# LayerNorm statistics on the Vector engine: one bn_stats per pair of rows, and the shorter batch chain that reads its output

A Trainium2 kernel in raw Bass, reviewed for correctness before it was run.

## The reference

~~~python
import numpy as np
import jax
import jax.numpy as jnp
def _softmax(x, axis=-1):
    return jax.nn.softmax(x, axis=axis)
def _gelu(x):
    return jax.nn.gelu(x, approximate=True)
def _silu(x):
    return jax.nn.silu(x)
def _sigmoid(x):
    return jax.nn.sigmoid(x)
def _layernorm(x, axis=-1, eps=1e-05):
    m = jnp.mean(x, axis=axis, keepdims=True)
    v = jnp.var(x, axis=axis, keepdims=True)
    return (x - m) / jnp.sqrt(v + eps)
def _scatter_add(tgt, idx, src, axis=0):
    return tgt.at[idx].add(src)
def _segment_sum(src, seg, n):
    return jax.ops.segment_sum(src, seg, n)
kernel_name = 'mk_gnn_preln_d2_gnn_r64_f84491'
def setup_inputs(seed: int=0):
    np.random.seed(seed)
    _w = jnp.asarray
    def _rec_inputs():
        import jax
        import jax.numpy as jnp
        _gk = jax.random.key(seed)
        x = -0.0001006 + 1 * jax.random.normal(jax.random.fold_in(_gk, 1), (100000, 96), jnp.float32)
        src = jax.random.randint(jax.random.fold_in(_gk, 2), (50000,), 0, 100000, jnp.int32)
        dst = jnp.minimum((100000 * jax.random.uniform(jax.random.fold_in(_gk, 3), (50000,)) ** 2.0).astype(jnp.int32), 99999)
        _o = jnp.argsort(dst, stable=True)
        src = src[_o]
        dst = dst[_o]
        edge_attr_96 = 5.93493e-05 + 1.00006 * jax.random.normal(jax.random.fold_in(_gk, 11), (50000, 96), jnp.float32)
        return (x, src, dst, edge_attr_96)
    x, src, dst, edge_attr_96 = _rec_inputs()
    def _L0_gnn_setup():
        import jax, jax.numpy as jnp
        import numpy as np
        N_NODES = 50000
        N_EDGES = 12500
        D = 96
        LN_EPS = 1e-05
        def _layer(h, src, dst, norm, n_nodes, W, b, g, be):
            h = h @ W
            msg = h[src] * norm[:, None]
            h = jax.ops.segment_sum(msg, dst, num_segments=n_nodes) + b
            h = jnp.tanh(h)
            mu = jnp.mean(h, axis=-1, keepdims=True)
            var = jnp.mean(jnp.square(h - mu), axis=-1, keepdims=True)
            h = (h - mu) * jax.lax.rsqrt(var + LN_EPS)
            return h * g + be
        key = jax.random.key(seed)
        ks = jax.random.split(key, 4)
        x = jax.random.normal(ks[0], (N_NODES, D), dtype=jnp.float32)
        edge_index = jax.random.randint(ks[1], (2, N_EDGES), 0, N_NODES, dtype=jnp.int64)
        scale = 1.0 / np.sqrt(D)
        W0 = jax.random.normal(ks[2], (D, D), dtype=jnp.float32) * scale
        W1 = jax.random.normal(ks[3], (D, D), dtype=jnp.float32) * scale
        b0 = jnp.zeros((D,), jnp.float32)
        b1 = jnp.zeros((D,), jnp.float32)
        g0 = jnp.ones((D,), jnp.float32)
        g1 = jnp.ones((D,), jnp.float32)
        be0 = jnp.zeros((D,), jnp.float32)
        be1 = jnp.zeros((D,), jnp.float32)
        return {'x': x, 'edge_index': edge_index, 'W0': W0, 'b0': b0, 'g0': g0, 'be0': be0, 'W1': W1, 'b1': b1, 'g1': g1, 'be1': be1}
    _L0_gnn_all = _L0_gnn_setup()
    _L0_gnn_in = {k: v for k, v in _L0_gnn_all.items() if k in ('W0', 'b0', 'g0', 'be0', 'W1', 'b1', 'g1', 'be1')}
    del _L0_gnn_all
    def _L1_gnn_setup():
        import jax, jax.numpy as jnp
        import numpy as np
        N_NODES = 50000
        N_EDGES = 12500
        DIM = 96
        key = jax.random.key(seed)
        k = jax.random.split(key, 6)
        x = jax.random.normal(k[0], (N_NODES, DIM), dtype=jnp.float32)
        edge_index = jax.random.randint(k[1], (2, N_EDGES), 0, N_NODES, dtype=jnp.int64)
        edge_attr = jax.random.normal(k[2], (N_EDGES, DIM), dtype=jnp.float32)
        scale = 1.0 / np.sqrt(DIM)
        W1 = jax.random.normal(k[3], (DIM, DIM), dtype=jnp.float32) * scale
        b1 = jnp.zeros((DIM,), dtype=jnp.float32)
        W2 = jax.random.normal(k[4], (DIM, DIM), dtype=jnp.float32) * scale
        b2 = jnp.zeros((DIM,), dtype=jnp.float32)
        return {'x': x, 'edge_index': edge_index, 'edge_attr': edge_attr, 'W1': W1, 'b1': b1, 'W2': W2, 'b2': b2}
    _L1_gnn_all = _L1_gnn_setup()
    _L1_gnn_in = {k: v for k, v in _L1_gnn_all.items() if k in ('W1', 'b1', 'W2', 'b2')}
    del _L1_gnn_all
    return {'x': x, 'src': src, 'dst': dst, 'edge_attr_96': edge_attr_96, 'L0_gnn_W0': _L0_gnn_in['W0'], 'L0_gnn_b0': _L0_gnn_in['b0'], 'L0_gnn_g0': _L0_gnn_in['g0'], 'L0_gnn_be0': _L0_gnn_in['be0'], 'L0_gnn_W1': _L0_gnn_in['W1'], 'L0_gnn_b1': _L0_gnn_in['b1'], 'L0_gnn_g1': _L0_gnn_in['g1'], 'L0_gnn_be1': _L0_gnn_in['be1'], 'L1_gnn_W1': _L1_gnn_in['W1'], 'L1_gnn_b1': _L1_gnn_in['b1'], 'L1_gnn_W2': _L1_gnn_in['W2'], 'L1_gnn_b2': _L1_gnn_in['b2']}
def reference(x, src, dst, edge_attr_96, L0_gnn_W0, L0_gnn_b0, L0_gnn_g0, L0_gnn_be0, L0_gnn_W1, L0_gnn_b1, L0_gnn_g1, L0_gnn_be1, L1_gnn_W1, L1_gnn_b1, L1_gnn_W2, L1_gnn_b2):
    import jax
    import jax.numpy as jnp
    def _L0_gnn_ref(x, edge_index, W0, b0, g0, be0, W1, b1, g1, be1):
        import jax, jax.numpy as jnp
        import numpy as np
        N_NODES = 50000
        N_EDGES = 12500
        D = 96
        LN_EPS = 1e-05
        def _layer(h, src, dst, norm, n_nodes, W, b, g, be):
            h = h @ W
            msg = h[src] * norm[:, None]
            h = jax.ops.segment_sum(msg, dst, num_segments=n_nodes) + b
            h = jnp.tanh(h)
            mu = jnp.mean(h, axis=-1, keepdims=True)
            var = jnp.mean(jnp.square(h - mu), axis=-1, keepdims=True)
            h = (h - mu) * jax.lax.rsqrt(var + LN_EPS)
            return h * g + be
        n = x.shape[0]
        loops = jnp.arange(n, dtype=edge_index.dtype)
        src = jnp.concatenate([edge_index[0], loops])
        dst = jnp.concatenate([edge_index[1], loops])
        deg = jax.ops.segment_sum(jnp.ones(src.shape, x.dtype), dst, num_segments=n)
        dis = jax.lax.rsqrt(deg)
        norm = dis[src] * dis[dst]
        h = _layer(x, src, dst, norm, n, W0, b0, g0, be0)
        h = _layer(h, src, dst, norm, n, W1, b1, g1, be1)
        return h
    def _L1_gnn_ref(x, edge_index, edge_attr, W1, b1, W2, b2):
        import jax, jax.numpy as jnp
        import numpy as np
        N_NODES = 50000
        N_EDGES = 12500
        DIM = 96
        src = edge_index[0]
        dst = edge_index[1]
        msg = jax.nn.relu(x[src] + edge_attr)
        aggr = jax.ops.segment_sum(msg, dst, num_segments=x.shape[0])
        h = x + aggr
        h = jax.nn.relu(h @ W1 + b1) @ W2 + b2
        return x + jax.nn.relu(h)
    edge_index = jnp.stack([src, dst])
    h = jnp.maximum(_layernorm(x, axis=-1), 0.0)
    x = x + _L0_gnn_ref(h, edge_index, L0_gnn_W0, L0_gnn_b0, L0_gnn_g0, L0_gnn_be0, L0_gnn_W1, L0_gnn_b1, L0_gnn_g1, L0_gnn_be1)
    h = jnp.maximum(_layernorm(x, axis=-1), 0.0)
    x = x + _L1_gnn_ref(h, edge_index, edge_attr_96, L1_gnn_W1, L1_gnn_b1, L1_gnn_W2, L1_gnn_b2)
    return x
_drawn_inputs = setup_inputs
def setup_inputs(seed=0):
    import zlib
    import numpy as np
    out = dict(_drawn_inputs(seed))
    spreads = {'L0_gnn_b0': (0.0, 0.1),
     'L0_gnn_g0': (1.0, 0.2),
     'L0_gnn_be0': (0.0, 0.1),
     'L0_gnn_b1': (0.0, 0.1),
     'L0_gnn_g1': (1.0, 0.2),
     'L0_gnn_be1': (0.0, 0.1),
     'L1_gnn_b1': (0.0, 0.388),
     'L1_gnn_b2': (0.0, 0.1)}
    factors = {}
    for name, (base, spread) in spreads.items():
        noise = np.random.default_rng([zlib.crc32(name.encode()), seed]).standard_normal(out[name].shape)
        drawn = base * np.exp(spread * noise) if base else spread * noise
        out[name] = jnp.asarray(drawn.astype(out[name].dtype))
    for name, factor in factors.items():
        out[name] = (out[name] * factor).astype(out[name].dtype)
    return out
~~~

## The kernel before

This version passed the check below.

Parts that the change does not touch are left out, as marked.

~~~python
import math
from collections import deque
from contextlib import ExitStack
import concourse.bass as bass
from concourse import mybir
class Item:
    def __init__(self, at, per, c, total):
        self.at, self.per, self.c, self.total = at, per, c, total
        self.index = c if at is None else at * per + c
    def of(self, ring, passes=0):
        slot = self.c % ring
        n = self.c // ring + passes * len(range(slot, self.total, ring))
        if self.at is not None:
            n = self.at * (self.per // ring) + n if self.per != ring else self.at + n
        return slot, n
    def last(self):
        return self.at is None and self.c == self.total - 1
def run_steps(eng, per_turn, stages):
    def events(turn):
        found = []
        for order, (lag, stage, items, total, lo, hi) in enumerate(stages):
            for j in range(items):
# ... lines 23 to 121 left out
class Count:
    def __init__(self):
        self.n = 0
    def up(self, by=1):
        self.n += by
        return self.n
def gnn_kernel(nc, x, src, dst, edge_attr, w0, b0, g0, be0, w1, b1, g1, be1, mw1, mb1, mw2, mb2, out):
    fp32, fp16, bf16, i32 = mybir.dt.float32, mybir.dt.float16, mybir.dt.bfloat16, mybir.dt.int32
    f32r = mybir.dt.float32r
    ALU = mybir.AluOpType
    ACT = mybir.ActivationFunctionType
    AX = mybir.AxisListType
    ds = bass.ds
    N, D = x.shape
    E = src.shape[0]
    P, S = 128, 8
    BLOCK = P * S
    BLOCKS = -(-N // BLOCK)
    PADDED = BLOCKS * BLOCK
    TAIL_P = (N - (BLOCKS - 1) * BLOCK) // S
    U = 4
    GROUP = P * U
    GROUPS = -(-E // GROUP)
    PER_P = GROUPS * U
    TAIL_E = (E - (GROUPS - 1) * GROUP) // U
    WIDE = D + 1
    SPARE = PADDED
    COLS = BLOCKS * S
    HALF = COLS // 2
    EPS = 1e-5
    HS = S // 2 * D
    HB = BLOCK // 2
    ROOT_GUESS = 0x5F3759DF
    ROOT_OPS = 10
    HOT_V, ROWS_V = 1, 3
    COLS4 = 4 * S
    BATCHES = -(-BLOCKS // 4)
    LIN_P, LIN = 125, E // 125
    X_RING, Y_RING, HOTS, QUADS, ATTRS, ROWS_P = 10, 10, 6, 12, 5, 3
    HIGHS = 5
    CHUNK = 12
# ... lines 163 to 165 left out
    SLOTS, SUPERS, PAIRS, QUAD_N = plan.slots, len(plan.supers), len(plan.pairs), len(plan.quads)
    GROUPS4 = SLOTS // P
    CHUNKS = [(i, plan.slot_of[i] + t, min(CHUNK, plan.tiles_of[i] - t))
              for i in range(SUPERS) for t in range(0, plan.tiles_of[i], CHUNK)]
    HOT_COLS = max((plan.supers[i][1] - plan.supers[i][0]) * S * n for i, _, n in CHUNKS)
    TILES_MAX = CHUNK
    assert GROUPS4 == 4 and SUPERS <= 128 and all(plan.pairs_at) and plan.at.index(BLOCKS - 1) >= X_RING + Y_RING
    table_d, table_w = (nc.dram_tensor(n, (PADDED, w), fp32, kind="Internal").ap()
                        for n, w in (("table_d", D), ("table_w", WIDE)))
    accum_d, accum_w = (nc.dram_tensor(n, (PADDED + GROUP, w), fp32, kind="Internal").ap()
                        for n, w in (("accum_d", D), ("accum_w", WIDE)))
    tables, accums, widths = (table_d, table_w, table_d), (accum_d, accum_w, accum_d), (D, WIDE, D)
    table0, table1, table2 = (nc.dram_tensor(n, (PADDED, w), fp32, kind="Internal").ap()
                              for n, w in (("table0", D + 1), ("table1", D + 3), ("table2", D + 2)))
    skip = nc.dram_tensor("skip", (PADDED, D), fp32, kind="Internal").ap()
# ... lines 181 to 209 left out
    with ctx:
        held.append(ctx)
        def sb(name, shape, dt=fp32):
            return held[-1].enter_context(nc.sbuf_tensor(name, shape, dt))
        def sbs(name, n, shape, dt=fp32):
            return [sb(f"{name}{i}_", shape, dt) for i in range(n)]
        def sem(name):
            return held[-1].enter_context(nc.semaphore(name))
        def sems(name, n):
            return [sem(f"{name}{i}") for i in range(n)]
        in_band = sb("in_band", [1, 1], i32)
        ps = [ctx.enter_context(nc.psum_tensor(f"ps{i}", [P, 2, 512], fp32)) for i in range(4)]
        ps_turn, ps_sum, ps_out = ps[0], ps[1], (ps[2], ps[3])
        lin_in, fast_weights, dst_in, src_in = sem("lin_in"), sem("fast_weights"), sem("dst_in"), sem("src_in")
        pool_set, pe_part = sem("pool_set"), sem("pe_part")
        dve_part, chunk_ready, chunk_used, root_known, v_step = (
            sem(n) for n in ("dve_part", "chunk_ready", "chunk_used", "root_known", "v_step"))
        CLEARED, COUNTED, STARTS, W1_READY, DST_READY, SRC_READY, FITS, DEG_KNOWN, FLAGGED = range(1, 10)
        SET_ONES, SET_BOUND, SET_FILL, SET_IDENT, SET_COUNTS, SET_EMPTY, SET_BANDS = range(1, 8)
        RANKED, TURNED_W1, TURNED_DST, DEG_COUNTED, TURNED_SRC, FITS_SUMMED = range(1, 7)
        fast = ExitStack()
        with fast:
            held.append(fast)
            ident_f = sb("ident_f", [P, P])
            node_at = sb("node_at", [P, S, P])
            w0a_f, mw2a_f = sb("w0a_f", [D + 1, D]), sb("mw2a_f", [D + 1, D])
            w1a_f, w1s_f = sb("w1a_f", [D + 3, D]), sb("w1s_f", [D, D])
            turn_w1 = sb("turn_w1", [D, 2])
            g0c_f, mw1s_f, mb1s_f = sb("g0c_f", [D, 1]), sb("mw1s_f", [D, D]), sb("mb1s_f", [D, 1])
            gain1_f, shift1_f = sb("gain1_f", [P, D]), sb("shift1_f", [P, D])
            dst_of, src_of = sb("dst_of", [P, SLOTS]), sb("src_of", [P, SLOTS], i32)
            ds2 = sb("ds2", [P, COLS, 2])
            starts = sb("starts", [1, SUPERS], i32)
            x_f = sbs("x_f", X_RING, [P, S, D])
            stat_a, stat_b = sbs("stat_a", 2, [P, COLS4, 6]), sbs("stat_b", 2, [P, COLS4, 6])
            mean_a, scale_a, shift_a, var_a, rstd_a, mean_b, var_c = (
                sbs(n, 2, [P, COLS4]) for n in ("mean_a", "scale_a", "shift_a", "var_a", "rstd_a", "mean_b", "var_c"))
            diff_f, sum_f, diff2_f, neg_f, square_f, gap_f = (
                sb(n, [P, COLS4]) for n in ("diff_f", "sum_f", "diff2_f", "neg_f", "square_f", "gap_f"))
            guess_f, power_f = sb("guess_f", [P, COLS4], i32), sbs("power_f", 3, [P, COLS4], i32)
            hot = sbs("hot", HOTS, [P, S * P], f32r)
            got_f = sbs("got_f", QUADS, [P, 4 * (D + 3)])
            high_f, low_f = (sbs(n, HIGHS, [P, 4 * (D + 3)], f32r) for n in ("high_f", "low_f"))
            in_f = sbs("in_f", 4, [P, S * (D + 3)])
            z_f = sbs("z_f", 2, [P, BLOCK])
            early = ExitStack()
            with early:
                held.append(early)
                ones = sb("ones", [P, LIN])
                dst_lin, dst_linf = sb("dst_lin", [LIN_P, LIN], i32), sb("dst_linf", [LIN_P, LIN])
                below = sbs("below", 2, [LIN_P, LIN])
                counts = sb("counts", [LIN_P, SUPERS])
                bound = sb("bound", [1, SUPERS])
                dst_rows, src_rows = sb("dst_rows", [P, GROUPS4, P], i32), sb("src_rows", [P, GROUPS4, P], i32)
                dst_rowsf, src_rowsf = sb("dst_rowsf", [P, GROUPS4, P]), sb("src_rowsf", [P, GROUPS4, P])
                dst_whole = sb("dst_whole", [P, SLOTS], i32)
                part_w, high_w, low_w = (sb(n, [P, SLOTS], i32) for n in ("part_w", "high_w", "low_w"))
                part_fl, col_fl = sb("part_fl", [P, SLOTS]), sb("col_fl", [P, SLOTS])
                band_lo, band_hi = sb("band_lo", [P, SLOTS]), sb("band_hi", [P, SLOTS])
                above, within = sb("above", [P, SLOTS]), sb("within", [P, SLOTS])
                fits = sb("fits", [P, 1])
                count_p, count_c = sb("count_p", [P, P]), sb("count_c", [P, COLS])
                zeros_b = sb("zeros_b", [P, HALF], bf16)
                hot_p = sbs("hot_p", 2, [P, TILES_MAX * P], bf16)
                hot_c = sbs("hot_c", 2, [P, HOT_COLS], bf16)
# ... lines 275 to 404 left out
        def row_slabs(i, w):
            k = i % 4 * S * w
            return rows_f[i // 4 % 3][:, k:k + S * w].rearrange("p (s d) -> p s d", s=S)
        def batch_rows(n, w):
            return rows_f[n % 3][:, 0:4 * S * w].rearrange("p (c d) -> p c d", d=w)
        def batch_cols(n):
# ... lines 411 to 439 left out
        def prologue_sync(sp):
            sp.dma_start(dst_lin[:, :], dst.rearrange("(p c) -> p c", c=LIN)).then_inc(lin_in, 16)
            for tile, w, b in ((w0a_f, w0, b0), (mw2a_f, mw2, mb2)):
                sp.dma_start(tile[0:D, :], w).then_inc(fast_weights, 16)
                sp.dma_start(tile[D:D + 1, :], row(b)).then_inc(fast_weights, 16)
            sp.dma_start(w1s_f[:, :], w1).then_inc(fast_weights, 16)
            sp.dma_start(w1a_f[D + 2:D + 3, :], row(b1)).then_inc(fast_weights, 16)
            sp.dma_start(mw1s_f[:, :], mw1).then_inc(fast_weights, 16)
            for tile, v in ((mb1s_f, mb1), (g0c_f, g0)):
                sp.dma_start(tile[:, :], v.rearrange("(d a) -> d a", a=1)).then_inc(fast_weights, 16)
            sp.dma_start(turn_w1[:, 1:2], be0.rearrange("(d a) -> d a", a=1)).then_inc(fast_weights, 16)
            for tile, v in ((gain1_f, g1), (shift1_f, be1)):
                sp.dma_start(tile[:, :], row(v).to_broadcast([P, D])).then_inc(fast_weights, 16)
            sp.wait_ge(dve_part, STARTS)
            for i, t_n in enumerate(plan.tiles_of):
# ... lines 455 to 458 left out
        def fast_sync(sp):
# ... lines 460 to 471 left out
            for layer in range(2):
                table_written(sp, layer)
                w = (D + 1, D + 3)[layer]
                table, to, to_w = ((table0, table1, D + 3), (table1, table2, D + 2))[layer]
                lag = (9, 16)[layer]
                def load_in(i):
# ... lines 478 to 499 left out
                for i in range(-3, BLOCKS + lag):
# ... lines 501 to 508 left out
                    if k >= 0:
                        if layer == 0:
                            sp.wait_ge(applied, BLOCKS + k + 1)
                        sp.wait_ge(cols_done, (layer + 1) * BATCHES + k // 4 + 1)
                        sp.dma_start(rows(to, plan.at[k]), row_slabs(k, to_w).rearrange("p s d -> p (s d)")
                                     ).then_inc(stored[k // 4 % 3], 16)
            table_written(sp, 2)
# ... lines 516 to 596 left out
        def spread(eng, i):
            k, j = i % len(x0_f), i // 4 % 2
            eng.wait_ge(scales_done, i // 4 + 1)
            for s in range(ROWS_P):
                c = i % 4 * S + s
                last = eng.tensor_scalar(x0_f[k][:, s, :], x0_f[k][:, s, :], scale_a[j][:, c:c + 1],
                                         shift_a[j][:, c:c + 1], ALU.mult, ALU.add)
            last.then_inc(spread_done, 1)
        def prologue_vector(dve):
# ... lines 606 to 610 left out
            dve.tensor_copy(dst_linf[:, :], dst_lin[:, :]).then_inc(v_step, 1)
            dve.wait_ge(v_step, step.up())
            for i, (b, _) in enumerate(plan.supers):
                if i >= 2:
                    dve.wait_ge(v_step, step.n - 1)
                dve.scalar_tensor_tensor(out=below[i % 2][:, :], in0=dst_linf[:, :], scalar=float(b * BLOCK),
                                         in1=ones[0:LIN_P, :], op0=ALU.is_lt, op1=ALU.mult,
                                         accum_out=counts[:, i:i + 1]).then_inc(v_step, 1)
                step.up()
            dve.wait_ge(v_step, step.n)
            dve.sem_inc(dve_part, 1)
# ... lines 622 to 633 left out
            dve.tensor_copy(dst_of[:, :], ps[1][:, 0, 0:SLOTS]).then_inc(v_step, 1)
            dve.wait_ge(v_step, step.up())
            dve.tensor_scalar(part_w[:, :], dst_whole[:, :], 3, P - 1, ALU.arith_shift_right, ALU.bitwise_and)
            dve.tensor_scalar(high_w[:, :], dst_whole[:, :], 10, 3, ALU.arith_shift_right, ALU.logical_shift_left)
            dve.tensor_scalar(low_w[:, :], dst_whole[:, :], S - 1, None, ALU.bitwise_and).then_inc(v_step, 1)
            dve.wait_ge(v_step, step.up())
            dve.tensor_copy(part_fl[:, :], part_w[:, :])
            dve.tensor_tensor(col_fl[:, :], high_w[:, :], low_w[:, :], ALU.add).then_inc(v_step, 1)
            dve.wait_ge(v_step, step.up())
            dve.wait_ge(pool_set, SET_COUNTS)
            for m, (i, slot, n) in enumerate(CHUNKS):
# ... lines 645 to 659 left out
            dve.tensor_tensor(within[:, :], dst_of[:, :], band_hi[:, :], ALU.is_lt).then_inc(v_step, 1)
            dve.wait_ge(v_step, step.up())
            dve.scalar_tensor_tensor(out=above[:, :], in0=above[:, :], scalar=1.0, in1=within[:, :], op0=ALU.mult,
                                     op1=ALU.mult, accum_out=fits[:, :]).then_inc(dve_part, 1)
# ... lines 664 to 666 left out
            dve.tensor_scalar(deg_f[:, :].rearrange("p (h c) -> p h c", h=2), ps[0][:, :, 0:HALF], 1.0, None, ALU.add
                              ).then_inc(dve_part, 1)
            dve.wait_ge(root_known, 1)
            dve.reciprocal(recip_f[:, :], root_f[:, :]).then_inc(v_step, 1)
            dve.wait_ge(v_step, step.up())
            dve.tensor_tensor(sq_f[:, :], recip_f[:, :], recip_f[:, :], ALU.mult).then_inc(v_step, 1)
            dve.wait_ge(v_step, step.up())
            dve.scalar_tensor_tensor(out=root_f[:, :], in0=sq_f[:, :], scalar=-0.5, in1=deg_f[:, :],
                                     op0=ALU.mult, op1=ALU.mult).then_inc(v_step, 1)
            dve.wait_ge(v_step, step.up())
            dve.scalar_tensor_tensor(out=ds2[:, :, 0], in0=root_f[:, :], scalar=1.5, in1=recip_f[:, :],
                                     op0=ALU.add, op1=ALU.mult).then_inc(v_step, 1)
            dve.wait_ge(v_step, step.up())
            dve.tensor_tensor(ds2[:, :, 1], ds2[:, :, 0], deg_f[:, :], ALU.mult).then_inc(v_step, 1)
            dve.wait_ge(v_step, step.up())
            dve.wait_ge(pe_part, FITS_SUMMED)
            dve.tensor_scalar(in_band[:, :], ps[2][0:1, 1, 0:1], float(E), None, ALU.is_equal).then_inc(dve_part, 1)
            return step
        def fast_vector(dve, step):
            waiting = deque()
            def tick():
                if waiting and next(waiting[0], None) is None:
                    waiting.popleft()
            def rest():
                while waiting:
                    tick()
            def inverse_root(st, at, mean2_t, var_t, to, c):
                dve.wait_ge(v_step, at)
                dve.tensor_tensor(diff_f[:, 0:c], st[:, 0:c, 1], st[:, 0:c, 4], ALU.subtract).then_inc(v_step, 1)
                at = step.up()
                yield True
                dve.tensor_tensor(mean2_t[:, 0:c], st[:, 0:c, 1], st[:, 0:c, 4], ALU.add)
                yield True
                dve.scalar_tensor_tensor(out=sum_f[:, 0:c], in0=st[:, 0:c, 2], scalar=EPS * D, in1=st[:, 0:c, 5],
                                         op0=ALU.add, op1=ALU.add)
                yield True
                dve.wait_ge(v_step, at)
                dve.scalar_tensor_tensor(out=diff2_f[:, 0:c], in0=diff_f[:, 0:c], scalar=0.25, in1=diff_f[:, 0:c],
                                         op0=ALU.mult, op1=ALU.mult).then_inc(v_step, 1)
                at = step.up()
                yield True
                dve.wait_ge(v_step, at)
                dve.scalar_tensor_tensor(out=var_t[:, 0:c], in0=sum_f[:, 0:c], scalar=1.0 / D,
                                         in1=diff2_f[:, 0:c], op0=ALU.mult, op1=ALU.add).then_inc(v_step, 1)
                at = step.up()
                yield True
                dve.wait_ge(v_step, at)
                dve.tensor_scalar(guess_f[:, 0:c], var_t[:, 0:c].bitcast(i32), 1, None, ALU.logical_shift_right)
                yield True
                dve.tensor_scalar(neg_f[:, 0:c], var_t[:, 0:c], -0.5, None, ALU.mult).then_inc(v_step, 1)
                at = step.up()
                yield True
                dve.wait_ge(v_step, at)
                dve.tensor_scalar(power_f[0][:, 0:c], guess_f[:, 0:c], -1.0, float(ROOT_GUESS), ALU.mult, ALU.add
                                  ).then_inc(v_step, 1)
                at = step.up()
                for k in range(3):
                    y = power_f[k][:, 0:c].bitcast(fp32)
                    end = to if k == 2 else power_f[k + 1][:, 0:c].bitcast(fp32)
                    yield True
                    dve.wait_ge(v_step, at)
                    dve.tensor_tensor(square_f[:, 0:c], y, y, ALU.mult).then_inc(v_step, 1)
                    at = step.up()
                    yield True
                    dve.wait_ge(v_step, at)
                    dve.tensor_tensor(gap_f[:, 0:c], square_f[:, 0:c], neg_f[:, 0:c], ALU.mult).then_inc(v_step, 1)
                    at = step.up()
                    yield True
                    dve.wait_ge(v_step, at)
                    dve.scalar_tensor_tensor(out=end, in0=gap_f[:, 0:c], scalar=1.5, in1=y, op0=ALU.add, op1=ALU.mult
                                             ).then_inc(v_step, 1)
                    at = step.up()
                yield True
                dve.wait_ge(v_step, at)
            def batch_free(stage, n):
                if stored_before(stage, n):
                    dve.wait_ge(stored[n % 3], stored_before(stage, n))
            def moments(st, i, tile):
                for s in range(S):
                    last = dve.bn_stats(st[:, i % 4 * S + s, :], tile[:, s, :])
                    if s < S - 1:
                        tick()
                if ends_batch(i):
                    last.then_inc(v_step, 1)
                    return step.up()
                return None
            def small0(n, at):
                c, j = batch_cols(n), n % 2
                cols = slice(4 * n * S, 4 * n * S + c)
                if n >= 2:
                    dve.wait_ge(applied, 4 * n - 4)
                yield from inverse_root(stat_a[j], at, mean_a[j], var_a[j], rstd_a[j][:, 0:c], c)
                dve.tensor_tensor(scale_a[j][:, 0:c], rstd_a[j][:, 0:c], ds2[:, cols, 0], ALU.mult).then_inc(v_step, 1)
                at = step.up()
                yield True
                dve.wait_ge(v_step, at)
                dve.scalar_tensor_tensor(out=shift_a[j][:, 0:c], in0=mean_a[j][:, 0:c], scalar=-0.5,
                                         in1=scale_a[j][:, 0:c], op0=ALU.mult, op1=ALU.mult).then_inc(scales_done, 1)
                yield True
                batch_free(0, n)
                dve.tensor_copy(batch_rows(n, D + 1)[:, 0:c, D], ds2[:, cols, 1]).then_inc(cols_done, 1)
            for i in range(BLOCKS):
                k, n = i % len(x0_f), i // 4
                dve.wait_ge(x0_in[k], 16 * (i // len(x0_f) + 1))
                at = moments(stat_a[n % 2], i, x0_f[k])
                if at:
                    waiting.append(small0(n, at))
            rest()
            def split_quad(layer, q):
                n, w = plan.quads[q][3], (D + 1, D + 3, D + 2)[layer]
                g, _ = quad_slot(layer, q)
                f, turn = high_slot(layer, q)
                if layer < 2:
                    dve.wait_ge(high_done, turn + 1)
                    dve.tensor_tensor(low_f[f][:, 0:n * w], got_f[g][:, 0:n * w], high_f[f][:, 0:n * w], ALU.subtract
                                      ).then_inc(quad_split, 1)
                    tick()
                    return
                got, high, low = (t[:, 0:n * w].rearrange("p (u d) -> p u d", u=n)[:, :, 0:D]
                                  for t in (got_f[g], high_f[f], low_f[f]))
                dve.wait_ge(messages, q + 1)
                high_free(dve, turn)
                dve.tensor_scalar(high, got, 0.0, None, ALU.max).then_inc(v_step, 1)
                at = step.up()
                dve.wait_ge(v_step, at)
                dve.scalar_tensor_tensor(out=low, in0=got, scalar=0.0, in1=high, op0=ALU.max, op1=ALU.subtract
                                         ).then_inc(quad_split, 1)
            split = [set(), set(), set()]
            def one_hots(layer, i):
                for m in plan.pairs_at[i]:
                    q, u, b, p0, pw = plan.pairs[m]
                    slot, turn = hot_slot(layer, m)
                    if q not in split[layer]:
                        split[layer].add(q)
                        split_quad(layer, q)
                    if turn >= HOTS:
                        dve.wait_ge(pair_done, turn - HOTS + 1)
                    c = plan.quads[q][1] + u
                    dve.tensor_scalar(hot_view(slot, pw), node_at[:, :, 0:pw], float(b * BLOCK + p0 * S),
                                      dst_of[:, c:c + 1], ALU.add, ALU.is_equal).then_inc(hot_ready_f, 1)
                    tick()
            def small1(layer, n, at):
                c, j = batch_cols(n), n % 2
                cols = slice(4 * n * S, 4 * n * S + c)
                if n >= 2:
                    if layer == 0:
                        dve.wait_ge(applied, BLOCKS + 4 * n - 4)
                    else:
                        dve.wait_ge(normed_f, 4 * n - 4)
                else:
                    dve.wait_ge(applied, (layer + 1) * BLOCKS)
                yield from inverse_root(stat_a[j], at, mean_a[j], var_a[j], rstd_a[j][:, 0:c], c)
                if layer == 1:
                    dve.scalar_tensor_tensor(out=shift_a[j][:, 0:c], in0=mean_a[j][:, 0:c], scalar=-0.5,
                                             in1=rstd_a[j][:, 0:c], op0=ALU.mult, op1=ALU.mult).then_inc(scales_done, 1)
                    return
                dve.tensor_tensor(scale_a[j][:, 0:c], rstd_a[j][:, 0:c], ds2[:, cols, 0], ALU.mult
                                  ).then_inc(scales_done, 1)
                yield True
                batch_free(1, n)
                dve.wait_ge(scales_done, (layer + 1) * BATCHES + n + 1)
                dve.scalar_tensor_tensor(out=batch_rows(n, D + 3)[:, 0:c, D], in0=mean_a[j][:, 0:c], scalar=0.5,
                                         in1=scale_a[j][:, 0:c], op0=ALU.mult, op1=ALU.mult)
                yield True
                dve.tensor_copy(batch_rows(n, D + 3)[:, 0:c, D + 1:D + 3], ds2[:, cols, :]).then_inc(cols_done, 1)
            def small2(n, at):
                c, j = batch_cols(n), n % 2
                rows_n = batch_rows(n, D + 2)
                yield from inverse_root(stat_b[j], at, mean_b[j], var_c[j], rows_n[:, 0:c, D + 1], c)
                dve.scalar_tensor_tensor(out=rows_n[:, 0:c, D], in0=mean_b[j][:, 0:c], scalar=-0.5,
                                         in1=rows_n[:, 0:c, D + 1], op0=ALU.mult, op1=ALU.mult).then_inc(cols_done, 1)
            def shift_x(i):
                k = i % X_RING
                dve.wait_ge(x_in_f[k], 16 * (i // X_RING + 1))
                if i < X_RING:
                    dve.wait_ge(applied, BLOCKS)
                dve.tensor_tensor(x_f[k][:, :, :], x_f[k][:, :, :], shift1_f[:, :].unsqueeze(1).to_broadcast([P, S, D]),
                                  ALU.add).then_inc(x_shifted, 1)
                tick()
            for layer in range(2):
                one_hots(layer, 0)
                for i in range(BLOCKS + (3 if layer == 0 else 12)):
                    if i + 1 < BLOCKS:
                        one_hots(layer, i + 1)
                    k = i - 2
                    if 0 <= k < BLOCKS:
                        dve.wait_ge(tanh_done, layer * BLOCKS + k + 1)
                        at = moments(stat_a[k // 4 % 2], k, y_f[k % Y_RING])
                        if at:
                            waiting.append(small1(layer, k // 4, at))
                    if layer == 0 and 0 <= i - 1 < BLOCKS:
                        shift_x(i - 1)
                    if i >= BLOCKS:
                        rest()
                    k = i - 8
                    if layer == 1 and 0 <= k < BLOCKS:
                        dve.wait_ge(normed_f, k + 1)
                        dve.tensor_tensor(y_f[k % Y_RING][:, :, :], y_f[k % Y_RING][:, :, :],
                                          gain1_f[:, :].unsqueeze(1).to_broadcast([P, S, D]), ALU.mult
                                          ).then_inc(gained_f, 1)
                        tick()
                    k = i - 11
                    if layer == 1 and 0 <= k < BLOCKS:
                        to = row_slabs(k, D + 2)
                        dve.wait_ge(summed_f, k + 1)
                        at = moments(stat_b[k // 4 % 2], k, to[:, :, 0:D])
                        if at:
                            waiting.append(small2(k // 4, at))
# ... lines 875 to 920 left out
        def fast_scalar(act):
# ... lines 922 to 924 left out
            for i in range(BLOCKS):
                k, n = i % len(x0_f), i // 4
                to = row_slabs(i, D + 1)
                act.wait_ge(scales_done, n + 1)
                if i % 4 == 0:
                    batch_free(0, n)
                for s in range(ROWS_P, S):
                    c = i % 4 * S + s
                    act.activation(to[:, s, 0:D], x0_f[k][:, s, :], ACT.Relu, bias=shift_a[n % 2][:, c:c + 1],
                                   scale=scale_a[n % 2][:, c:c + 1])
                act.wait_ge(spread_done, i + 1)
                act.activation(to[:, 0:ROWS_P, 0:D], x0_f[k][:, 0:ROWS_P, :], ACT.Relu).then_inc(applied, 1)
            def evict(layer, i):
                w = (D + 1, D + 3, D)[layer]
# ... lines 939 to 958 left out
            def scale_rows(i):
                n = i // 4
                to, y = row_slabs(i, D + 3), y_f[i % Y_RING]
                act.wait_ge(scales_done, BATCHES + n + 1)
                if i % 4 == 0:
                    batch_free(1, n)
                for s in range(S):
                    c = i % 4 * S + s
                    last = act.activation(to[:, s, 0:D], y[:, s, :], ACT.Copy, scale=scale_a[n % 2][:, c:c + 1])
                last.then_inc(applied, 1)
            def normalize(i):
# ... lines 970 to 972 left out
                for s in range(S):
                    c = i % 4 * S + s
                    last = act.activation(y[:, s, :], y[:, s, :], ACT.Identity, bias=shift_a[n % 2][:, c:c + 1],
                                          scale=rstd_a[n % 2][:, c:c + 1])
                last.then_inc(normed_f, 1)
            def take_high(layer, i):
# ... lines 979 to 1071 left out
        def fast_tensor(pe):
# ... lines 1073 to 1106 left out
            def project(layer, i):
                w = (D + 1, D + 3)[layer]
                to = ps[2 + i % 2]
                pe.wait_ge(evicted, layer * BLOCKS + i + 1)
                if i >= 2:
# ... lines 1112 to 1114 left out
                for s in range(S):
                    last = pe.matmul(to[:, s // 4, s % 4 * D:(s % 4 + 1) * D], z_f[i % 2][0:w, s * P:(s + 1) * P],
                                     (w0a_f, w1a_f)[layer][:, :], start=True, stop=True)
                last.then_inc(projected, 1)
# ... lines 1119 to 1152 left out
        def general_sync(sp):
            sp.wait_ge(tail_clear, 1)
            for tile, v in ((dst_i, dst), (src_i, src)):
                full = (GROUPS - 1) * GROUP
                sp.dma_start(tile[:, 0:PER_P - U].rearrange("p (g u) -> p g u", u=U),
                             v[0:full].rearrange("(g p u) -> p g u", p=P, u=U)).then_inc(edges_in, 16)
                sp.dma_start(tile[0:TAIL_E, PER_P - U:PER_P],
                             v[full:E].rearrange("(p u) -> p u", u=U)).then_inc(edges_in, 16)
            for tile, w, b in ((w0a, w0, b0), (mw2a, mw2, mb2)):
                sp.dma_start(tile[0:D, :], w).then_inc(weights_in, 16)
                sp.dma_start(tile[D:D + 1, :], row(b)).then_inc(weights_in, 16)
            sp.dma_start(w1s[:, :], w1).then_inc(weights_in, 16)
            sp.dma_start(w1a[D + 1:D + 2, :], row(b1)).then_inc(weights_in, 16)
            sp.dma_start(mw1s[:, :], mw1).then_inc(weights_in, 16)
            for tile, v in ((mb1s, mb1), (g0c, g0), (be0c, be0)):
                sp.dma_start(tile[:, :], v.rearrange("(d a) -> d a", a=1)).then_inc(weights_in, 16)
            for tile, v in ((gain1, g1), (shift1, be1)):
                sp.dma_start(tile[:, :], row(v).to_broadcast([P, D])).then_inc(weights_in, 16)
            sp.wait_ge(consts_ready, 1)
            for t, w in ((accum_d, D), (accum_w, WIDE)):
# ... lines 1173 to 1315 left out
        def general_pool(pool):
# ... lines 1317 to 1335 left out
            run_steps(pool, 4, [groups(0, hot_parts)])
            def power(var_ready, var_t, rstd_t, rstd_ready, passes=0):
                def stage(it):
                    j, n = it.of(4, passes)
                    pool.wait_ge(var_ready[j], n + 1)
                    pool.tensor_tensor(rstd_t[j][:, :], var_t[j][:, :], neg_half[:, :].to_broadcast([P, S]),
                                       ALU.pow).then_inc(rstd_ready[j], 1)
                return stage
# ... lines 1344 to 1384 left out
        def general_vector(dve):
# ... lines 1386 to 1399 left out
            dve.tensor_tensor(dst_sp[:, :].rearrange("p (g u) -> p g u", u=U),
                              dst_f[:, :].rearrange("p (g u) -> p g u", u=U),
                              spare_f[:, :].unsqueeze(1).to_broadcast([P, GROUPS, U]), ALU.subtract)
            for u in range(U):
                dve.tensor_scalar(before[:, u, :], place[:, :], float(u), None, ALU.is_lt).then_inc(index_ready, 1)
# ... lines 1405 to 1431 left out
            dve.scalar_tensor_tensor(out=dis[:, :], in0=deg[:, :], scalar=1.5, in1=dis[:, :],
                                     op0=ALU.add, op1=ALU.mult).then_inc(dis_ready, 1)
            def variance(st, m2, md, ms, md2, va, step, src_t, var_ready, passes=0):
                def stage(it):
                    j, _ = it.of(4, passes)
                    s, done = step, 3 * (it.index + passes * BLOCKS)
                    rows_in = src_t[it.of(len(src_t))[0]]
                    for i in range(S):
                        last = dve.bn_stats(st[j][:, i, :], rows_in[:, i, :])
                    last.then_inc(s, 1)
                    dve.wait_ge(s, done + 1)
                    dve.tensor_tensor(md[j][:, :], st[j][:, :, 1], st[j][:, :, 4], ALU.subtract).then_inc(s, 1)
                    dve.tensor_tensor(m2[j][:, :], st[j][:, :, 1], st[j][:, :, 4], ALU.add)
                    dve.scalar_tensor_tensor(out=ms[j][:, :], in0=st[j][:, :, 2], scalar=EPS * D,
                                             in1=st[j][:, :, 5], op0=ALU.add, op1=ALU.add)
                    dve.wait_ge(s, done + 2)
                    dve.scalar_tensor_tensor(out=md2[j][:, :], in0=md[j][:, :], scalar=0.25, in1=md[j][:, :],
# ... lines 1449 to 1475 left out
            run_steps(dve, 8, [first_blocks(2, scales0), first_blocks(0, stats0), first_blocks(2, apply0)])
            def copy_scaled(to, of):
                return dve.tensor_scalar(to, of, 1.0, None, ALU.mult)
            def one_round(r, lead):
                blocks, halves, at_step = behind(r, lead)
# ... lines 1481 to 1616 left out
        def general_scalar(act):
# ... lines 1618 to 1636 left out
            def one_round(r, lead):
# ... lines 1638 to 1662 left out
                def apply(it):
                    q, m = it.of(4, r + 1)
                    act.wait_ge(c_ab[q], 2 * m + 2)
                    if r == 1:
                        j, n = it.of(2)
                        act.wait_ge(d_gained[j], n)
                        to = normed[j][:, :, :]
                    else:
                        act.wait_ge(c_stored[q], 32 * m)
                        to = wide(h_out[q], WIDE)
                    for i in range(S):
                        last = act.activation(to[:, i, 0:D], tanhs[q][:, i, :], ACT.Identity,
                                              bias=ln_b[q][:, i:i + 1], scale=ln_a[q][:, i:i + 1])
                    last.then_inc(c_applied[q], 1)
# ... lines 1677 to 1833 left out
_INS = ['x', 'src', 'dst', 'edge_attr_96', 'L0_gnn_W0', 'L0_gnn_b0', 'L0_gnn_g0', 'L0_gnn_be0', 'L0_gnn_W1',
        'L0_gnn_b1', 'L0_gnn_g1', 'L0_gnn_be1', 'L1_gnn_W1', 'L1_gnn_b1', 'L1_gnn_W2', 'L1_gnn_b2']
def kernel(**inputs):
    import numpy as np
    import concourse.bacc as bacc
    from concourse.bass_utils import run_bass_kernel_spmd
    nc = bacc.Bacc("TRN2", target_bir_lowering=False, num_devices=1)
    arrays, args = {}, []
    for name in _INS:
        a = np.ascontiguousarray(inputs[name])
        arrays[f"in_{name}"] = a
        args.append(nc.dram_tensor(f"in_{name}", a.shape, mybir.dt.from_np(a.dtype), kind="ExternalInput").ap())
    x = inputs["x"]
    args.append(nc.dram_tensor("out_0", x.shape, mybir.dt.float32, kind="ExternalOutput").ap())
# ... lines 1848 to 1850 left out
~~~

## The change

The change halves the number of `bn_stats` instructions in the fast path. Two rows are streamed interleaved, so the even-element and odd-element halves of the result become the count, mean and summed squares of each row. The steps that merged even and odd moments disappear: variance becomes one `tensor_scalar`, and the shift is taken straight from the mean field of `stat_a` or `stat_b`. The scratch tiles for the merge are dropped, and the first stage gets two extra `tick()` calls per block so that each batch's deferred chain still finishes during the next batch.

~~~diff
--- before.py
+++ after.py
@@ -240,13 +240,12 @@
             dst_of, src_of = sb("dst_of", [P, SLOTS]), sb("src_of", [P, SLOTS], i32)
             ds2 = sb("ds2", [P, COLS, 2])
             starts = sb("starts", [1, SUPERS], i32)
             x_f = sbs("x_f", X_RING, [P, S, D])
-            stat_a, stat_b = sbs("stat_a", 2, [P, COLS4, 6]), sbs("stat_b", 2, [P, COLS4, 6])
-            mean_a, scale_a, shift_a, var_a, rstd_a, mean_b, var_c = (
-                sbs(n, 2, [P, COLS4]) for n in ("mean_a", "scale_a", "shift_a", "var_a", "rstd_a", "mean_b", "var_c"))
-            diff_f, sum_f, diff2_f, neg_f, square_f, gap_f = (
-                sb(n, [P, COLS4]) for n in ("diff_f", "sum_f", "diff2_f", "neg_f", "square_f", "gap_f"))
+            stat_a, stat_b = sbs("stat_a", 2, [P, COLS4, 3]), sbs("stat_b", 2, [P, COLS4, 3])
+            scale_a, shift_a, var_a, rstd_a, var_c = (
+                sbs(n, 2, [P, COLS4]) for n in ("scale_a", "shift_a", "var_a", "rstd_a", "var_c"))
+            neg_f, square_f, gap_f = (sb(n, [P, COLS4]) for n in ("neg_f", "square_f", "gap_f"))
             guess_f, power_f = sb("guess_f", [P, COLS4], i32), sbs("power_f", 3, [P, COLS4], i32)
             hot = sbs("hot", HOTS, [P, S * P], f32r)
             got_f = sbs("got_f", QUADS, [P, 4 * (D + 3)])
             high_f, low_f = (sbs(n, HIGHS, [P, 4 * (D + 3)], f32r) for n in ("high_f", "low_f"))
@@ -689,26 +688,11 @@
                     waiting.popleft()
             def rest():
                 while waiting:
                     tick()
-            def inverse_root(st, at, mean2_t, var_t, to, c):
+            def inverse_root(st, at, var_t, to, c):
                 dve.wait_ge(v_step, at)
-                dve.tensor_tensor(diff_f[:, 0:c], st[:, 0:c, 1], st[:, 0:c, 4], ALU.subtract).then_inc(v_step, 1)
-                at = step.up()
-                yield True
-                dve.tensor_tensor(mean2_t[:, 0:c], st[:, 0:c, 1], st[:, 0:c, 4], ALU.add)
-                yield True
-                dve.scalar_tensor_tensor(out=sum_f[:, 0:c], in0=st[:, 0:c, 2], scalar=EPS * D, in1=st[:, 0:c, 5],
-                                         op0=ALU.add, op1=ALU.add)
-                yield True
-                dve.wait_ge(v_step, at)
-                dve.scalar_tensor_tensor(out=diff2_f[:, 0:c], in0=diff_f[:, 0:c], scalar=0.25, in1=diff_f[:, 0:c],
-                                         op0=ALU.mult, op1=ALU.mult).then_inc(v_step, 1)
-                at = step.up()
-                yield True
-                dve.wait_ge(v_step, at)
-                dve.scalar_tensor_tensor(out=var_t[:, 0:c], in0=sum_f[:, 0:c], scalar=1.0 / D,
-                                         in1=diff2_f[:, 0:c], op0=ALU.mult, op1=ALU.add).then_inc(v_step, 1)
+                dve.tensor_scalar(var_t[:, 0:c], st[:, 0:c, 2], 1.0 / D, EPS, ALU.mult, ALU.add).then_inc(v_step, 1)
                 at = step.up()
                 yield True
                 dve.wait_ge(v_step, at)
                 dve.tensor_scalar(guess_f[:, 0:c], var_t[:, 0:c].bitcast(i32), 1, None, ALU.logical_shift_right)
@@ -741,11 +725,13 @@
             def batch_free(stage, n):
                 if stored_before(stage, n):
                     dve.wait_ge(stored[n % 3], stored_before(stage, n))
             def moments(st, i, tile):
-                for s in range(S):
-                    last = dve.bn_stats(st[:, i % 4 * S + s, :], tile[:, s, :])
-                    if s < S - 1:
+                for s in range(0, S, 2):
+                    c = i % 4 * S + s
+                    last = dve.bn_stats(st[:, c:c + 2, :].rearrange("p c k -> p (c k)"),
+                                        tile[:, s:s + 2, :].rearrange("p c d -> p d c"))
+                    if s < S - 2:
                         tick()
                 if ends_batch(i):
                     last.then_inc(v_step, 1)
                     return step.up()
@@ -754,22 +740,24 @@
                 c, j = batch_cols(n), n % 2
                 cols = slice(4 * n * S, 4 * n * S + c)
                 if n >= 2:
                     dve.wait_ge(applied, 4 * n - 4)
-                yield from inverse_root(stat_a[j], at, mean_a[j], var_a[j], rstd_a[j][:, 0:c], c)
+                yield from inverse_root(stat_a[j], at, var_a[j], rstd_a[j][:, 0:c], c)
                 dve.tensor_tensor(scale_a[j][:, 0:c], rstd_a[j][:, 0:c], ds2[:, cols, 0], ALU.mult).then_inc(v_step, 1)
                 at = step.up()
                 yield True
                 dve.wait_ge(v_step, at)
-                dve.scalar_tensor_tensor(out=shift_a[j][:, 0:c], in0=mean_a[j][:, 0:c], scalar=-0.5,
+                dve.scalar_tensor_tensor(out=shift_a[j][:, 0:c], in0=stat_a[j][:, 0:c, 1], scalar=-1.0,
                                          in1=scale_a[j][:, 0:c], op0=ALU.mult, op1=ALU.mult).then_inc(scales_done, 1)
                 yield True
                 batch_free(0, n)
                 dve.tensor_copy(batch_rows(n, D + 1)[:, 0:c, D], ds2[:, cols, 1]).then_inc(cols_done, 1)
             for i in range(BLOCKS):
                 k, n = i % len(x0_f), i // 4
                 dve.wait_ge(x0_in[k], 16 * (i // len(x0_f) + 1))
                 at = moments(stat_a[n % 2], i, x0_f[k])
+                tick()
+                tick()
                 if at:
                     waiting.append(small0(n, at))
             rest()
             def split_quad(layer, q):
@@ -814,27 +802,27 @@
                     else:
                         dve.wait_ge(normed_f, 4 * n - 4)
                 else:
                     dve.wait_ge(applied, (layer + 1) * BLOCKS)
-                yield from inverse_root(stat_a[j], at, mean_a[j], var_a[j], rstd_a[j][:, 0:c], c)
+                yield from inverse_root(stat_a[j], at, var_a[j], rstd_a[j][:, 0:c], c)
                 if layer == 1:
-                    dve.scalar_tensor_tensor(out=shift_a[j][:, 0:c], in0=mean_a[j][:, 0:c], scalar=-0.5,
+                    dve.scalar_tensor_tensor(out=shift_a[j][:, 0:c], in0=stat_a[j][:, 0:c, 1], scalar=-1.0,
                                              in1=rstd_a[j][:, 0:c], op0=ALU.mult, op1=ALU.mult).then_inc(scales_done, 1)
                     return
                 dve.tensor_tensor(scale_a[j][:, 0:c], rstd_a[j][:, 0:c], ds2[:, cols, 0], ALU.mult
                                   ).then_inc(scales_done, 1)
                 yield True
                 batch_free(1, n)
                 dve.wait_ge(scales_done, (layer + 1) * BATCHES + n + 1)
-                dve.scalar_tensor_tensor(out=batch_rows(n, D + 3)[:, 0:c, D], in0=mean_a[j][:, 0:c], scalar=0.5,
+                dve.scalar_tensor_tensor(out=batch_rows(n, D + 3)[:, 0:c, D], in0=stat_a[j][:, 0:c, 1], scalar=1.0,
                                          in1=scale_a[j][:, 0:c], op0=ALU.mult, op1=ALU.mult)
                 yield True
                 dve.tensor_copy(batch_rows(n, D + 3)[:, 0:c, D + 1:D + 3], ds2[:, cols, :]).then_inc(cols_done, 1)
             def small2(n, at):
                 c, j = batch_cols(n), n % 2
                 rows_n = batch_rows(n, D + 2)
-                yield from inverse_root(stat_b[j], at, mean_b[j], var_c[j], rows_n[:, 0:c, D + 1], c)
-                dve.scalar_tensor_tensor(out=rows_n[:, 0:c, D], in0=mean_b[j][:, 0:c], scalar=-0.5,
+                yield from inverse_root(stat_b[j], at, var_c[j], rows_n[:, 0:c, D + 1], c)
+                dve.scalar_tensor_tensor(out=rows_n[:, 0:c, D], in0=stat_b[j][:, 0:c, 1], scalar=-1.0,
                                          in1=rows_n[:, 0:c, D + 1], op0=ALU.mult, op1=ALU.mult).then_inc(cols_done, 1)
             def shift_x(i):
                 k = i % X_RING
                 dve.wait_ge(x_in_f[k], 16 * (i // X_RING + 1))
~~~

## The check

The check is the build for the chip, then a run in the instruction-level simulator with its race detector on. The run must end, and the outputs must be finite and agree with the reference within bounds. The ways it can end:

A. it passes
B. a data race: two accesses to the same memory (SBUF, PSUM or DRAM) that nothing orders, a PSUM bank conflict among them
C. a semaphore race: a wait that different increments can meet, or an increment or clear that is not ordered with a wait and can change what the wait sees
D. deadlock or hang: instructions wait on each other for ever, whether the build finds the cycle, the simulator stops, or the run times out
E. NaN or inf turns up in an output or on the way
F. wrong values: finite, but they differ from the reference by more than the check allows
G. a read of memory that was never written or still holds another tile's data, or an access out of bounds
H. the build refuses the kernel: no space, an operand or instruction that the hardware rules do not allow, or a check of the builder such as low-precision accumulation
I. the chip stops the program with an error

## The review, before the run

**Layout and arithmetic.** `tile[:, s:s+2, :].rearrange("p c d -> p d c")` streams row s and row s+1 alternately, 192 elements in all. The output `st[:, c:c+2, :]` merges to six contiguous values, (count, mean, M2) per row. M2/D + EPS equals the old variance. The mean is no longer doubled, so the factors -0.5 and 0.5 correctly become -1.0 and 1.0. In `small2` the input rows have pitch D+2, which the pattern carries. What remains is whether the builder and simulator accept a three-dimensional `bn_stats` input and flatten it in stream order. That is likely.

**Step count of the deferred chains.** `inverse_root` now takes 13 calls of `next`. In `small0` the scale is issued on tick 14, the shift on tick 15 and the column copy on tick 16. The first stage gives 3+2 ticks per block, 20 per batch, so the chain finishes in time.

**Deadlock in layer 1.** `dve.wait_ge(normed_f, k + 1)` at i = 4n+8 needs `scales_done` of batch n, which comes on tick 14. For n = 0 the ticks before that wait are 9 plus the `one_hots` ticks of three blocks. Two pairs per block are enough. Later batches also get ticks from `gained_f` and `stat_b`. `small2(m)` gets at least 14 ticks before the next `small1` is queued, so the FIFO does not hold it up.

**Layer 0.** With about three `one_hots` ticks per block, the scale still lands at i = 4n+7, as before. Semaphore totals for `scales_done` and `cols_done` are unchanged, and each `v_step` increment keeps its `step.up()`.

**Lifetime of `stat_a`.** This place deserves the least trust. Before, `stat_a[j]` was read only by the first three steps of the chain, and later `v_step` waits closed those reads long before batch n+2 wrote the buffer. Now the shift `scalar_tensor_tensor` reads `stat_a[j][:, 0:c, 1]` near the end, and it increments `scales_done`, not `v_step`.

In the first stage the Vector engine proceeds as follows:
- The shift of batch n is issued on tick 15, at the end of block 4n+6.
- Block 4n+7 issues tick 16 (`tensor_copy`) and four `bn_stats`. The deque is then empty, so its other ticks do nothing, and `small0(n+1)` is appended last.
- Block 4n+8 waits on `x0_in`, then its first `bn_stats` writes `stat_a[n % 2][:, 0:2, :]`.
- Only after that does a tick run the `v_step` wait of `small0(n+1)`.

So no visible Vector wait covers the shift before that write. `batch_free(0, n)` concerns an older batch. The `x0_in` load appears to come from a long ring (`x_f` and `y_f` together, by the assert on `X_RING + Y_RING`), so it depends on blocks far earlier than batch n. The pair is an unguarded write-after-read on one engine, first met at n = 0, block 8.

In-order hardware would very likely give the right data. The code elsewhere suggests that the detector wants a semaphore even on one engine: `below[i % 2]` is guarded with `dve.wait_ge(v_step, step.n - 1)` against a mere second write. The Trainium skill's page "VectorE: DVE Perf Modes" warns that the drain between Vector instructions is not a data-visibility fence, though its measured case is read-after-write.

The layer loops escape this. There a `shift_x` or `gained_f` tick runs the next chain's `v_step` wait before the buffer is rewritten. `stat_b` is covered by the `small1` waits, or by `rest()` at the end. Stage boundaries are ordered through the table stores.

**Other checks.** Dropped tiles (`mean_a`, `diff_f`, `sum_f`) have no remaining reader in the visible code. Every stats column read was written. Space shrinks.

The doubt left is whether the detector exempts same-engine write-after-read.

A 0.40, B 0.43, C 0.01, D 0.05, E 0.01, F 0.04, G 0.01, H 0.05, I 0.00

Forecast: B

## The result

The version failed with a data race.

~~~text
RaceCondition: Single-core race (core 0)
WRITE(stat_a0_) without proper synchronization with prior op READ(stat_a0_) which is DVE instruction #207, but this WRITE is only synchronized with DVE instructions through #206.
Prior Instruction I-13781 : DVE TensorScalarPtr wait:S[v_step]>=61 out=[dt.float32@shift_a0__set:[[32, 128], [1, 32]]] in=[dt.float32@stat_a0__set+1:[[96, 128], [3, 32]], -1, dt.float32@scale_a0__set:[[32, 128], [1, 32]]] op0=AluOpType.mult reverse0=False op1=AluOpType.mult reverse1=False apply_transpose=False is_tensor_scalar_addr=False is_scalar_tensor_tensor=True is_tensor_tensor_scan=False negate_second_output=False  update:S[scales_done]++1
Current Instruction I-13789 : DVE BNStats wait:S[x0_in8]>=16 out=[dt.float32@stat_a0__set:[[96, 128], [1, 6]]] in=[dt.float32@x_f8__set:[[768, 128], [1, 96], [96, 2]]] 
~~~

## The repair

A later version passed the same check. Against the failing version:

~~~diff
--- before.py
+++ after.py
@@ -719,19 +719,22 @@
                     dve.wait_ge(v_step, at)
                     dve.scalar_tensor_tensor(out=end, in0=gap_f[:, 0:c], scalar=1.5, in1=y, op0=ALU.add, op1=ALU.mult
                                              ).then_inc(v_step, 1)
                     at = step.up()
                 yield True
                 dve.wait_ge(v_step, at)
             def batch_free(stage, n):
                 if stored_before(stage, n):
                     dve.wait_ge(stored[n % 3], stored_before(stage, n))
+            mean_read = {}
             def moments(st, i, tile):
+                if i % 4 == 0 and id(st) in mean_read:
+                    dve.wait_ge(*mean_read[id(st)])
                 for s in range(0, S, 2):
                     c = i % 4 * S + s
                     last = dve.bn_stats(st[:, c:c + 2, :].rearrange("p c k -> p (c k)"),
                                         tile[:, s:s + 2, :].rearrange("p c d -> p d c"))
                     if s < S - 2:
                         tick()
                 if ends_batch(i):
                     last.then_inc(v_step, 1)
                     return step.up()
@@ -742,18 +745,19 @@
                 if n >= 2:
                     dve.wait_ge(applied, 4 * n - 4)
                 yield from inverse_root(stat_a[j], at, var_a[j], rstd_a[j][:, 0:c], c)
                 dve.tensor_tensor(scale_a[j][:, 0:c], rstd_a[j][:, 0:c], ds2[:, cols, 0], ALU.mult).then_inc(v_step, 1)
                 at = step.up()
                 yield True
                 dve.wait_ge(v_step, at)
                 dve.scalar_tensor_tensor(out=shift_a[j][:, 0:c], in0=stat_a[j][:, 0:c, 1], scalar=-1.0,
                                          in1=scale_a[j][:, 0:c], op0=ALU.mult, op1=ALU.mult).then_inc(scales_done, 1)
+                mean_read[id(stat_a[j])] = scales_done, n + 1
                 yield True
                 batch_free(0, n)
                 dve.tensor_copy(batch_rows(n, D + 1)[:, 0:c, D], ds2[:, cols, 1]).then_inc(cols_done, 1)
             for i in range(BLOCKS):
                 k, n = i % len(x0_f), i // 4
                 dve.wait_ge(x0_in[k], 16 * (i // len(x0_f) + 1))
                 at = moments(stat_a[n % 2], i, x0_f[k])
                 tick()
                 tick()
@@ -801,34 +805,37 @@
                         dve.wait_ge(applied, BLOCKS + 4 * n - 4)
                     else:
                         dve.wait_ge(normed_f, 4 * n - 4)
                 else:
                     dve.wait_ge(applied, (layer + 1) * BLOCKS)
                 yield from inverse_root(stat_a[j], at, var_a[j], rstd_a[j][:, 0:c], c)
                 if layer == 1:
                     dve.scalar_tensor_tensor(out=shift_a[j][:, 0:c], in0=stat_a[j][:, 0:c, 1], scalar=-1.0,
                                              in1=rstd_a[j][:, 0:c], op0=ALU.mult, op1=ALU.mult).then_inc(scales_done, 1)
+                    mean_read[id(stat_a[j])] = scales_done, 2 * BATCHES + n + 1
                     return
                 dve.tensor_tensor(scale_a[j][:, 0:c], rstd_a[j][:, 0:c], ds2[:, cols, 0], ALU.mult
                                   ).then_inc(scales_done, 1)
                 yield True
                 batch_free(1, n)
                 dve.wait_ge(scales_done, (layer + 1) * BATCHES + n + 1)
                 dve.scalar_tensor_tensor(out=batch_rows(n, D + 3)[:, 0:c, D], in0=stat_a[j][:, 0:c, 1], scalar=1.0,
-                                         in1=scale_a[j][:, 0:c], op0=ALU.mult, op1=ALU.mult)
+                                         in1=scale_a[j][:, 0:c], op0=ALU.mult, op1=ALU.mult).then_inc(v_step, 1)
+                mean_read[id(stat_a[j])] = v_step, step.up()
                 yield True
                 dve.tensor_copy(batch_rows(n, D + 3)[:, 0:c, D + 1:D + 3], ds2[:, cols, :]).then_inc(cols_done, 1)
             def small2(n, at):
                 c, j = batch_cols(n), n % 2
                 rows_n = batch_rows(n, D + 2)
                 yield from inverse_root(stat_b[j], at, var_c[j], rows_n[:, 0:c, D + 1], c)
                 dve.scalar_tensor_tensor(out=rows_n[:, 0:c, D], in0=stat_b[j][:, 0:c, 1], scalar=-1.0,
                                          in1=rows_n[:, 0:c, D + 1], op0=ALU.mult, op1=ALU.mult).then_inc(cols_done, 1)
+                mean_read[id(stat_b[j])] = cols_done, 2 * BATCHES + n + 1
             def shift_x(i):
                 k = i % X_RING
                 dve.wait_ge(x_in_f[k], 16 * (i // X_RING + 1))
                 if i < X_RING:
                     dve.wait_ge(applied, BLOCKS)
                 dve.tensor_tensor(x_f[k][:, :, :], x_f[k][:, :, :], shift1_f[:, :].unsqueeze(1).to_broadcast([P, S, D]),
                                   ALU.add).then_inc(x_shifted, 1)
                 tick()
             for layer in range(2):
~~~

## Which parts matter

Each of these was run through the same check:

- only the part of the repair at lines 728 to 729 (from `def moments(st, i, tile):`) of the failing version: failed with a data race, as before
- the repair without its part at lines 751 to 751 (from `yield True`) of the failing version: failed with a data race, as before
- the repair without its part at lines 810 to 810 (from `return`) of the failing version: passed the check
- the repair without its part at lines 817 to 817 (from `in1=scale_a[j][:, 0:c], op0=ALU.mult, op1=ALU.mult)`) of the failing version: passed the check
- the repair without its part at lines 826 to 826 (from `def shift_x(i):`) of the failing version: passed the check

## Why

**Fault.** The change moves the last read of the statistics buffer to near the end of the deferred chain and puts no wait after it. In the version before, `stat_a[j]` was read only by the first three steps of `inverse_root`. The `v_step` waits later in the same chain covered those reads. Now the shift in `small0` reads it directly:

`dve.scalar_tensor_tensor(out=shift_a[j][:, 0:c], in0=stat_a[j][:, 0:c, 1], scalar=-1.0,`

That instruction increments `scales_done`, not `v_step`. The only step left in the chain is the `tensor_copy`, and it has no `v_step` wait.

**Order of events.** The message names the first `bn_stats` of block 8. The wait `x0_in8>=16` is `16 * (i // len(x0_f) + 1)` in the first round of the ring, so i = 8, and the output starts at element 0 of `stat_a0_`.

- `small0(0)` is queued after block 3. Each block gives three ticks inside `moments` and two after it. `inverse_root` takes 13 calls of `next`.
- The scale is therefore issued on tick 14 and the shift on tick 15. Both fall on the two ticks that end block 6.
- The shift waits for `v_step>=61`, which is the scale's increment. This fits "only synchronized with DVE instructions through #206" if #206 is the scale, which is inferred; the message itself gives #207 to the shift.
- In block 7, tick 16 issues the `tensor_copy`, which empties the deque, and the other four ticks do nothing. `small0(1)` is appended after the last of them.
- Block 8 waits for `x0_in[8]`, a first-round load, and then writes `stat_a[0]`. The first tick that could run the `v_step` wait of `small0(1)` comes after that write.

Nothing therefore orders the shift's read before the write.

**Repair.** Two parts work together. `small0` records `mean_read[id(stat_a[j])] = scales_done, n + 1` when it issues the shift. `moments` waits on the recorded pair before the first `bn_stats` of a batch. Block 8 then waits for `scales_done` to reach 1, which the shift increments on completion. This is a real ordering of the write after the read, so it cures the race and does not merely silence the check.

The runs confirm that the `small0` entry is needed; that the `moments` part is needed follows from the code, since no other line reads `mean_read`. With the `moments` part alone, nothing is ever recorded, no wait is emitted, and the race returns. Without the `small0` line the race also returns.

**Parts that were not needed.** Leaving out the entry in layer 1 of `small1`, or the layer 0 entry with its added `v_step` increment, or the entry in `small2`, still passes each time. Those reads are ordered without the entry. In layer 0, a `shift_x` or one-hot tick can reach the next chain's `v_step` wait before the buffer is rewritten. In layer 1, the `normed_f` wait follows the Scalar engine's use of `shift_a`. Which of these orderings closes each case is a reading of the code. Dropping all three entries at once was not run.

The interleaved `bn_stats` pattern and the new factors are not at fault, since the repaired version keeps them and passes. Dropping `mean_a` is what makes the shift read `stat_a` directly, but the repair did not need to bring that tile back.

Appending `small0` before the two extra ticks would let its `v_step` wait run ahead of block 8. That would be another way to close the gap; not run.

## On a chip

Probably only the checker objects: the Vector queue is in order, and a `tensor_copy` and four `bn_stats` stand between the read and the write. The Trainium skill's page "VectorE: DVE Perf Modes" measures stale data between two instructions only for a read after a write and finds that one intervening Vector instruction removes it. It gives no measurement of a write after a read between two instructions, so harm is not strictly ruled out.

## The review in hindsight

The forecast was B, and the cause it named is the one in the message. The deciding step was counting ticks until the deque ran dry: "Block 4n+8 waits on `x0_in`, then its first `bn_stats` writes `stat_a[n % 2][:, 0:2, :]`", with "Only after that does a tick run the `v_step` wait of `small0(n+1)`". It placed the first meeting "at n = 0, block 8", which is the tool's `x0_in8` and `x_f8`.

The claim that the layer loops escape and that `stat_b` is covered also held: removing any one of the three matching entries from the repair still passed.

The forecast was narrow, 0.43 against 0.40 for passing. The open doubt was whether the detector exempts a write after a read on one engine. The guard on `below[i % 2]` hinted at an answer but concerns a second write, so the visible code did not settle it.

## What to carry to other kernels

When a change makes a later instruction read a buffer directly where it used to read a derived copy, recount the buffer's lifetime: its last read has moved, and waits that once followed it may now come before it. Find the wait between that last read and the next write even when both are on one engine, because this race detector flags a write after a read there too. In code driven by ticks or generators, count the calls and check whether the queue is empty at the moment that relies on it.
